# A change to a kernel

A Trainium2 kernel in raw Bass. Each change is traced through the code before it is run; then its result is given, and at the end why.

## The kernel

This version passes the check below. Parts that the changes do not touch are left out, as marked.

~~~python
from contextlib import ExitStack
from typing import Any, NamedTuple
import numpy as np
import concourse.bass as bass
from concourse import mybir
F32 = mybir.dt.float32
F16 = mybir.dt.float16
F32R = mybir.dt.float32r
BF16 = mybir.dt.bfloat16
I16 = mybir.dt.int16
ACT = mybir.ActivationFunctionType
ALU = mybir.AluOpType
AX_X = mybir.AxisListType.X
P = 128
BANK = 512
SLOTS = 4
UNROLL = 4
LN_EPS, RMS_EPS = 1e-5, 1e-6
QK_SCALE = 1.0 / 128.0
QK_LIFT = 32.0
GELU_C0 = float(np.sqrt(2.0 / np.pi))
GELU_C1 = GELU_C0 * 0.044715
ACT_FRAC, W_FRAC = 16.0, 64.0
Q_MIN, Q_MAX = -128.0, 127.0
ROTARY_BASE = 2500
class Batch(NamedTuple):
    base: Any
    off: int
    def plus(self, d):
        return Batch(self.base, self.off + d)
    def inside(self, total):
        return not isinstance(self.base, int) or 0 <= self.base + self.off < total
    def has(self, d):
        return not isinstance(self.base, int) or self.base + self.off - d >= 0
FIRST, SECOND, THIRD = Batch(0, -1), Batch(0, 0), Batch(0, 1)
def done(j):
    return j.base + j.off + 1
def half(j, n):
    return (j.base + j.off) * 2 + n + 1
def landed(j):
    return j.base * (16 // SLOTS) + 16 * (j.off // SLOTS) + 16
def decoder_layer(nc, x, ctx_rows, ctx_cols, wq, wk, wv, wo, w1_cols, b1, w2_cols, b2, tables, out):
    B, T, M = x.shape
    S = ctx_rows.shape[1]
    _, H, D = wq.shape
    HD = H * D
    F = b1.shape[0]
    MC = M // P
    FC = F // P
    SC = 3
    SP = S // SC
    HH = H // 2
    HALF = D // 2
    VW = D + 1
    OH = BANK // VW
    assert S == SC * SP and D == P and HH * T <= BANK and SP <= P and B % UNROLL == 0 and UNROLL % SLOTS == 0
    with ExitStack() as stack:
        def sb(name, shape, dt=F32):
            return stack.enter_context(nc.sbuf_tensor(name, shape, dt))
        def sem(name):
            return stack.enter_context(nc.semaphore(name))
        ident = sb("ident", [P, P])
# ... lines 63 to 99 left out
        xn1 = sb("xn1", [T, M])
        xnT_hi = sb("xnT_hi", [P, MC, T], F32R)
        xnT_lo = sb("xnT_lo", [P, MC, T], F32R)
        sq = sb("sq", [T, 2, HD])
        turn_c = sb("turn_c", [T, 2, HD])
        turn_s = sb("turn_s", [T, 2, HD])
# ... lines 106 to 114 stand in the diff
        oT_lo = sb("oT_lo", [P, H, T], F32R)
        x2 = sb("x2", [T, 2, M])
        xn2 = sb("xn2", [T, M])
        xn2T = sb("xn2T", [P, MC, T])
        ctxT = sb("ctxT", [P, 2, MC, S])
        h_sq = sb("h_sq", [SP, SC * T])
# ... lines 121 to 126 left out
        xq_int = sb("xq_int", [T, M], I16)
        xq = sb("xq", [T, M], BF16)
        xqT = sb("xqT", [P, MC, T], BF16)
        f_int = sb("f_int", [P, FC * T], I16)
        f_q = sb("f_q", [P, FC, T], BF16)
        y_all = sb("y_out", [P, SLOTS, M])
        y_out = y_all[0:T]
        w1_int = sb("w1_int", [P, FC * M], I16)
        w2_int = y_all[:, :, :].rearrange("p a m -> p (a m)").bitcast(I16)
# ... lines 136 to 142 stand in the diff
        oT_ps = psum[:, 2:4, 0:HH * T]
        y_ps = bank(6, M)[0:T]
        xn2T_ps = bank(6, MC * T)
        h_ps = bank(7, SC * T)[0:SP]
# ... lines 147 to 153 stand in the diff
        qkv_in = [sem(f"w{n}{c}_in") for n in "qkv" for c in range(MC)]
        x_landed = [sem(f"x_landed{s}") for s in range(SLOTS)]
        ctx_landed = [sem(f"ctx_landed{s}") for s in range(SLOTS)]
        ctxT_landed = [sem(f"ctxT_landed{s}") for s in range(SLOTS)]
        out_stored = [sem(f"out_stored{s}") for s in range(SLOTS)]
        ident_b_done, const_done, w_hi_done, w_lo_done, wo_done = map(sem, (
# ... lines 160 to 172 stand in the diff
        mv_done = [sem(f"mv_done{n}") for n in range(3)]
        ve_done = [sem(f"ve_done{n}") for n in range(3)]
# ... lines 175 to 182 stand in the diff
            "g_hi_done", "g_lo_done", "ctx_hi_done", "ctx_lo_done"))
        x3b_done, xq_int_done, xq_done, f_q_done, out_done = map(sem, (
# ... lines 185 to 191 stand in the diff
            for i in (FIRST, SECOND, THIRD):
                body(i)
            for n in range(2, UNROLL):
                body(Batch(0, n))
            with eng.Fori(1, end // UNROLL) as turn:
                base = eng.snap(turn * UNROLL)
                for u in range(UNROLL):
                    body(Batch(base, u))
            for n in range(end, B + 3):
                body(Batch(0, n))
        block = stack.enter_context(nc.Block())
        @block.sync
        def _(sp):
            def load_x(j):
                sp.dma_start(x_in[:, j.off % SLOTS, :], x_at(j)).then_inc(x_landed[j.off % SLOTS], 16)
            def load_ctx(j):
                sp.dma_start(ctx_in[:, j.off % 2], ctx_at(j)).then_inc(ctx_landed[j.off % SLOTS], 16)
            def load_ctxT(j):
                sp.dma_start(ctxT[:, j.off % 2], ctx_cols[bass.ds(j.base + j.off, 1)].rearrange(
                    "o (c p) s -> (o p) c s", p=P)).then_inc(ctxT_landed[j.off % SLOTS], 16)
# ... lines 212 to 216 left out
            sp.dma_start(ident[:, :], tables[0:P, 0:P]).then_inc(ident_in, 16)
# ... lines 218 to 222 left out
            sp.dma_start(cos_t[:, :], tables[P:P + T, 0:D]).then_inc(table_in, 16)
            sp.dma_start(sin_t[:, :], tables[P + T:P + 2 * T, 0:D]).then_inc(table_in, 16)
            sp.dma_start(b1_raw[:, :], b1.rearrange("(p c) -> p c", c=FC)).then_inc(b_in, 16)
            sp.dma_start(b2_raw[:, :], b2.rearrange("(o f) -> o f", o=1).broadcast_to([T, M])).then_inc(b_in, 16)
            load_ctx(Batch(0, 0))
            load_ctxT(Batch(0, 0))
            sp.wait_ge(w_lo_done, 3 * MC)
            sp.dma_start(w1_raw, w1_cols).then_inc(w1_in, 16)
            sp.dma_start(w2_raw, w2_cols).then_inc(w2_in, 16)
            sp.dma_start(wo_raw, wo.rearrange("h d m -> d h m")).then_inc(wo_in, 16)
            for n in range(1, SLOTS):
                if n > 1:
                    load_x(Batch(0, n))
# ... lines 236 to 243 stand in the diff
                                 y_out[:, d.off % SLOTS, :]).then_inc(out_stored[d.off % SLOTS], 16)
                nxt = c.plus(2)
                if c.inside(B) and nxt.inside(B):
                    sp.wait_ge(ctx_lo_done, done(c))
                    load_ctx(nxt)
# ... lines 249 to 258 stand in the diff
        def _(pool):
            pool.memset(nhalf[:, :], -0.5).then_inc(const_done, 1)
            pool.memset(ln_eps[:, :], LN_EPS).then_inc(const_done, 1)
            pool.memset(rms_eps[:, :], RMS_EPS / QK_LIFT ** 2).then_inc(const_done, 1)
            pool.memset(v_sb[:, :, D:VW], 1.0).then_inc(const_done, 1)
            pool.memset(pool_cell[:, :], 0.0).then_inc(const_done, 1)
            pool.wait_ge(const_done, 5)
            def carry_wait():
                pool.tensor_tensor(pool_cell[:, :], pool_cell[:, :], pool_cell[:, :], ALU.mult)
# ... lines 268 to 273 left out
            def rms_root(w, j):
                pool.wait_ge(qk_summed[w], done(j))
                pool.tensor_tensor(ms[:, w, :], ss[:, w, :], rms_eps[:, :], ALU.add).then_inc(qk_ms_done[w], 1)
                pool.wait_ge(qk_ms_done[w], done(j))
                pool.tensor_tensor(rms[:, w, :], ms[:, w, :], nhalf[:, 0:H], ALU.pow).then_inc(qk_rms_done[w], 1)
            def split_ctx(j):
                pool.wait_ge(ctx_hi_done, done(j))
                pool.tensor_tensor(ctx_lo[:, :, :], ctx_in[:, j.off % 2], ctx_hi[:, :, :].bitcast(F32),
                                   ALU.subtract).then_inc(ctx_lo_done, 1)
# ... lines 283 to 285 left out
            def mask_later_keys(j):
                pool.wait_ge(exp_done, done(j))
                carry_wait()
                p = p_sb.rearrange("k (h t) -> k h t", h=H)
                pool.affine_select(out=p, in_=p, compare_op=ALU.is_ge, fill=0.0, base=0,
                                   pattern=[[0, H], [1, T]], channel_multiplier=-1).then_inc(p_done, 1)
            def body(i):
                a, b, c, d, n, m = i, i.plus(-1), i.plus(-2), i.plus(-3), i.plus(1), i.plus(2)
                A, B_, C, D_, N, M_ = (j.inside(B) for j in (a, b, c, d, n, m))
                if i is FIRST:
                    root(0, n)
                if B_ and not A:
# ... lines 298 to 307 stand in the diff
                    rms_root(1, a)
                if C:
                    add_b2(c)
                if B_:
                    root(1, b)
                if M_:
                    root(0, m)
            iterations(pool, body)
        @block.vector
        def _(dve):
# ... lines 318 to 364 left out
            def split_wo(n):
                dve.wait_ge(wo_done, 1)
                hs = slice(n * HH, (n + 1) * HH)
                dve.tensor_tensor(wo_lo[:, hs, :], wo_raw[:, hs, :], wo_hi[:, hs, :].bitcast(F32),
                                  ALU.subtract).then_inc(wo_done, 1)
            def normalise_x2(j):
                dve.wait_ge(rstd_done[1], done(j))
                dve.tensor_scalar(xn2[:, :], x2[:, j.off % 2, :], mv[1][:, 0:1], rstd[1][:, 0:1],
                                  ALU.subtract, ALU.mult).then_inc(xn2_done, 1)
            def sum_squares(w, j, hs=slice(0, H)):
                dve.wait_ge(qk_squared[w], done(j))
                return dve.tensor_reduce(ss[:, w, hs], heads(sq[:, w, :])[:, hs, :], AX_X, ALU.add)
            def heads(ap):
                return ap.rearrange("t (h d) -> t h d", h=H)
            def turn_cos(w, j):
                dve.wait_ge(qk_squared[w], done(j))
                dve.tensor_tensor(turn_c[:, w, :].rearrange("t (b h d) -> t b h d", b=2, d=D),
                                  (q_ps, k_ps)[w].rearrange("t b (h d) -> t b h d", d=D),
                                  cos_t[:, :].unsqueeze(1).unsqueeze(1).broadcast_to([T, 2, HH, D]),
                                  ALU.mult).then_inc(cos_done[w], 1)
            def turn_sin(w, j):
                halves = (q_ps, k_ps)[w].rearrange("t b (h two f) -> t (b h) two f", two=2, f=HALF)[:, :, ::-1, :]
                table = sin_t[:, :].rearrange("t (two f) -> t two f", two=2).unsqueeze(1).broadcast_to([T, H, 2, HALF])
                dve.tensor_tensor(turn_s[:, w, :].rearrange("t (h two f) -> t h two f", two=2, f=HALF),
                                  halves, table, ALU.mult).then_inc(sin_done[w], 1)
            def turn(w, j):
# ... lines 391 to 401 stand in the diff
                                         op0=ALU.add, op1=ALU.mult).then_inc(h_u_done, 1)
            def gelu_outer(j):
                dve.wait_ge(tanh_done, done(j))
                dve.scalar_tensor_tensor(out=g[:, :], in0=h_t[:, :], scalar=1.0,
                                         in1=h_ps, op0=ALU.add, op1=ALU.mult).then_inc(g_done, 1)
            def invert_sums(j):
                dve.wait_ge(o_ready, done(j))
                full = H // OH
                rest = H - full * OH
                for ps, hs, nb in ((o_ps[:, 0:full, :], slice(0, full * OH), full),
                                   (o_ps[:, full:full + 1, 0:rest * VW], slice(full * OH, H), 1)):
                    dve.reciprocal(rden[:, hs].rearrange("t (b h) -> t b h", b=nb).unsqueeze(3),
                                   ps.rearrange("t b (h e) -> t b h e", e=VW)[:, :, :, D:VW]).then_inc(rden_done, 1)
            def split_g(j):
                dve.wait_ge(g_hi_done, done(j))
                dve.tensor_tensor(g_lo[:, :, :].rearrange("s c t -> s (c t)"), g[:, :],
                                  g_hi[:, :, :].rearrange("s c t -> s (c t)").bitcast(F32),
                                  ALU.subtract).then_inc(g_lo_done, 1)
            def residual_ctx(j):
                dve.wait_ge(ctxout_ready, done(j))
                dve.scalar_tensor_tensor(out=x3[:, :], in0=ctx_ps, scalar=0.5, in1=x2[:, j.off % 2, :],
                                         op0=ALU.mult, op1=ALU.add).then_inc(x3_done, 1)
                dve.wait_ge(x3_done, done(j))
                layer_stats((2, x3[:, :], j))
            def quantise_x3(j):
                dve.wait_ge(rstd_done[2], done(j))
                dve.tensor_scalar(xq_int[:, :], x3[:, :], mv[2][:, 0:1], rstd[2][:, 0:1],
# ... lines 429 to 439 stand in the diff
                dve.tensor_tensor(oT_lo[:, hs, :].rearrange("p h t -> p (h t)"), oT_ps[:, n, :],
                                  oT_hi[:, hs, :].rearrange("p h t -> p (h t)").bitcast(F32),
                                  ALU.subtract).then_inc(oT_lo_done, 1)
            def clip_hidden(j):
                for n in range(2):
                    dve.wait_ge(f_int_done, half(j, n))
# ... lines 446 to 448 left out
            def residual_attention(j):
                dve.wait_ge(y_ready, done(j))
                dve.tensor_tensor(x2[:, j.off % 2, :], y_ps, x_in[:, j.off % SLOTS, :], ALU.add).then_inc(x2_done, 1)
            def residual_out(j):
                dve.wait_ge(f2_ready, done(j))
                dve.wait_ge(x3b_done, done(j))
                if j.has(SLOTS):
                    dve.wait_ge(out_stored[j.off % SLOTS], landed(j.plus(-SLOTS)))
                dve.scalar_tensor_tensor(out=y_out[:, j.off % SLOTS, :], in0=f2_ps, scalar=1.0 / (ACT_FRAC * W_FRAC),
                                         in1=x3b[:, :], op0=ALU.mult, op1=ALU.add).then_inc(out_done, 1)
            def body(i):
                a, b, c, d, n, m = i, i.plus(-1), i.plus(-2), i.plus(-3), i.plus(1), i.plus(2)
                A, B_, C, D_, N, M_ = (j.inside(B) for j in (a, b, c, d, n, m))
                if i is FIRST:
# ... lines 463 to 469 left out
                    dve.tensor_copy(ident_b[:, :], ident[:, :]).then_inc(ident_b_done, 1)
# ... lines 471 to 473 left out
                if i is SECOND:
                    normalise_x(n)
                    dve.wait_ge(table_in, 32)
                    turn_cos(0, a)
                    turn_sin(0, a)
                    sum_squares(0, a).then_inc(q_summed, 1)
                    split_xnT(n)
                    turn(0, a)
                    sum_squares(1, a).then_inc(k_summed, 1)
# ... lines 483 to 500 stand in the diff
                    layer_stats(x_rows(n))
                    clip_weights(1)
                    fixed_biases()
                if D_:
                    residual_out(d)
# ... lines 506 to 548 stand in the diff
                    wait_x(m)
                if B_:
                    dve.wait_ge(x2_done, done(b))
                if B_ or M_:
                    layer_stats(*([x2_rows(b)] if B_ else []), *([x_rows(m)] if M_ else []))
                if C:
                    clip_hidden(c)
            iterations(dve, body)
        @block.scalar
        def _(act):
            def copy(dst, src):
                return act.activation(dst, src, ACT.Copy)
            def split_projections():
                split_xnT(Batch(0, 0))
                for n in range(3):
                    for c in range(MC):
                        act.wait_ge(qkv_in[n * MC + c], 16)
                        copy(wqkv_hi[:, c, n, :], w_raw[:, c, n, :]).then_inc(w_hi_done, 1)
            def round_weights(n):
                act.wait_ge((w1_in, w2_in)[n], 16)
                act.activation((w1_int[:, :], w2_int)[n], (w1_raw, w2_raw)[n], ACT.Copy,
                               scale=W_FRAC).then_inc(w_int_done, 1)
# ... lines 571 to 580 stand in the diff
                               ACT.Square, scale=1.0 / (D ** 0.5 * QK_LIFT)).then_inc(qk_squared[w], 1)
            def copy_xn2T(j):
                act.wait_ge(xn2T_ready, done(j))
                copy(xn2T[:, :, :].rearrange("p c t -> p (c t)"), xn2T_ps).then_inc(xn2T_copied, 1)
            def softmax_exp(j):
                act.wait_ge(s_ready, done(j))
                act.activation(p_sb[:, :].rearrange("k (b n) -> k b n", b=2), s_ps, ACT.Exp,
                               scale=QK_SCALE / QK_LIFT ** 2).then_inc(exp_done, 1)
            def square_h(j):
                act.wait_ge(h_ready, done(j))
                act.activation(h_sq[:, :], h_ps, ACT.Square, scale=GELU_C1 ** 0.5).then_inc(h_squared, 1)
# ... lines 592 to 594 left out
            def split_g(j):
                act.wait_ge(g_done, done(j))
                copy(g_hi[:, :, :].rearrange("s c t -> s (c t)"), g[:, :]).then_inc(g_hi_done, 1)
            def split_ctx(j):
                act.wait_ge(ctx_landed[j.off % SLOTS], landed(j))
                if j.has(1):
                    act.wait_ge(ctxout_ready, done(j.plus(-1)))
                copy(ctx_hi[:, :, :], ctx_in[:, j.off % 2]).then_inc(ctx_hi_done, 1)
            def copy_v(n, j):
                act.wait_ge(v_ready, half(j, n))
                copy(v_sb[:, n * HH:(n + 1) * HH, 0:D],
                     v_ps[:, n, :].rearrange("t (h d) -> t h d", d=D)).then_inc(v_copied, 1)
            def split_oT(n, j):
                act.wait_ge(oT_ready, half(j, n))
                copy(oT_hi[:, n * HH:(n + 1) * HH, :].rearrange("p h t -> p (h t)"),
                     oT_ps[:, n, :]).then_inc(oT_hi_done, 1)
            def normalise_o(n, j):
                act.wait_ge(rden_done, 2 * done(j))
                for h in range(n * HH, (n + 1) * HH):
# ... lines 614 to 628 stand in the diff
            def hidden(j):
                for c in range(FC):
                    if c % (FC // 2) == 0:
                        act.wait_ge(f_ready, half(j, c // (FC // 2)))
                    last = act.activation(f_int[:, c * T:(c + 1) * T],
                                          f_ps[:, c // (FC // 2), (c % (FC // 2)) * T:(c % (FC // 2) + 1) * T],
                                          ACT.Relu, bias=b1_col[:, c:c + 1], scale=1.0 / W_FRAC)
                    if c % (FC // 2) == FC // 2 - 1:
                        last.then_inc(f_int_done, 1)
            def split_xnT(j):
                act.wait_ge(xnT_ready, done(j))
                copy(xnT_hi[:, :, :].rearrange("p c t -> p (c t)"), xnT_ps).then_inc(xnT_hi_done, 1)
            def body(i):
                a, b, c, d, n, m = i, i.plus(-1), i.plus(-2), i.plus(-3), i.plus(1), i.plus(2)
                A, B_, C, D_, N, M_ = (j.inside(B) for j in (a, b, c, d, n, m))
                if i is FIRST:
                    split_projections()
                    return
                if i is SECOND:
                    square_qk(0, a)
                    square_qk(1, a)
                    copy_v(0, a)
# ... lines 651 to 698 stand in the diff
                    hidden(c)
            iterations(act, body)
        @block.tensor
        def _(pe):
            def split_products(dst, pairs, first=True, last=True):
                terms = [(lh, rh) for l, r in pairs for lh, rh in ((l[0], r[0]), (l[0], r[1]), (l[1], r[0]))]
                for k, (lh, rh) in enumerate(terms):
                    product = pe.matmul(dst, lh, rh, start=first and k == 0, stop=last and k == len(terms) - 1)
                return product
            def project(w, j, ps, ready, only=None):
                for group in ([only] if only is not None else range(HD // BANK),):
                    for c in range(MC):
                        if i_first(j):
                            pe.wait_ge(w_lo_done, w * MC + c + 1)
                        for left, rights in ((xnT_hi, (wqkv_hi, wqkv_lo)), (xnT_lo, (wqkv_hi,))):
                            for n in group:
                                for right in rights:
                                    last = pe.matmul(ps[:, n, :], left[:, c, :], right[:, c, w, n * BANK:(n + 1) * BANK],
# ... lines 717 to 735 stand in the diff
                pe.wait_ge(v_copied, half(j, 1))
                for h in range(H):
                    at = (h % OH) * VW
                    last = pe.matmul(o_ps[:, h // OH, at:at + VW], p_sb[:, h * T:(h + 1) * T], v_sb[:, h, :],
                                     start=h % OH == 0, stop=h % OH == OH - 1 or h == H - 1, skip_group_check=True)
                last.then_inc(o_ready, 1)
            def transpose_o(n, j):
                pe.wait_ge(on_done, half(j, n))
                for h in range(n * HH, (n + 1) * HH):
                    last = pe.transpose(oT_ps[:, n, (h % HH) * T:(h % HH + 1) * T],
                                        on[:, h * D:(h + 1) * D], ident[0:T, 0:T])
                last.then_inc(oT_ready, 1)
            def project_out(heads, j):
                for h in heads:
                    if h % HH == 0:
                        if i_first(j):
                            pe.wait_ge(wo_done, 2 + h // HH)
                        pe.wait_ge(oT_lo_done, half(j, h // HH))
                    last = split_products(y_ps, [((oT_hi[:, h, :], oT_lo[:, h, :]), (wo_hi[:, h, :], wo_lo[:, h, :]))],
# ... lines 755 to 759 left out
            def transpose_rows(dst, src, ready):
                for c in range(MC):
                    last = pe.transpose(dst[:, c * T:(c + 1) * T], src[:, c * P:(c + 1) * P], ident[0:T, 0:T])
                last.then_inc(ready, 1)
            def ctx_hidden(j):
                pe.wait_ge(xn2T_copied, done(j))
                pe.wait_ge(ctxT_landed[j.off % SLOTS], landed(j))
                for c in range(SC):
                    for m in range(MC):
                        last = pe.matmul(h_ps[:, c * T:(c + 1) * T], ctxT[:, j.off % 2, m, c * SP:(c + 1) * SP], xn2T[:, m, :],
                                         start=m == 0, stop=m == MC - 1)
                last.then_inc(h_ready, 1)
            def ctx_out(j):
                pe.wait_ge(g_lo_done, done(j))
                pe.wait_ge(ctx_lo_done, done(j))
                last = split_products(ctx_ps, [((g_hi[:, c, :], g_lo[:, c, :]), (ctx_hi[:, c, :], ctx_lo[:, c, :]))
                                               for c in range(SC)])
                last.then_inc(ctxout_ready, 1)
            def transpose_xq(j):
                pe.wait_ge(xq_done, done(j))
                for m in range(MC):
                    last = pe.transpose(xqT_ps[:, m * T:(m + 1) * T], xq[:, m * P:(m + 1) * P], ident_b[0:T, 0:T])
                last.then_inc(xqT_ready, 1)
            def hidden_units(j):
# ... lines 784 to 786 left out
                for c in range(FC):
                    dst = f_ps[:, c // (FC // 2), (c % (FC // 2)) * T:(c % (FC // 2) + 1) * T]
                    for m in range(MC):
                        last = pe.matmul(dst, w1T[:, m, c, :], xqT[:, m, :], start=m == 0, stop=m == MC - 1)
                    if c % (FC // 2) == FC // 2 - 1:
                        last.then_inc(f_ready, 1)
            def out_units(j):
                for c in range(FC):
                    if c % (FC // 2) == 0:
                        pe.wait_ge(f_q_done, half(j, c // (FC // 2)))
                    last = pe.matmul(f2_ps, f_q[:, c, :], w2T[:, c, :], start=c == 0, stop=c == FC - 1)
                last.then_inc(f2_ready, 1)
            def body(i):
                a, b, c, d, n, m = i, i.plus(-1), i.plus(-2), i.plus(-3), i.plus(1), i.plus(2)
                A, B_, C, D_, N, M_ = (j.inside(B) for j in (a, b, c, d, n, m))
                if i is FIRST:
# ... lines 803 to 854 stand in the diff
                    pe.wait_ge(xn1_done, done(n))
                    if A:
                        pe.wait_ge(v_copied, half(a, 0))
                    transpose_rows(xnT_ps, xn1, xnT_ready)
                if B_:
                    project_out(range(0, HH // 2), b)
                if C:
# ... lines 862 to 869 left out
def tables_of(T, D):
    half = D // 2
# ... lines 872 to 879 left out
def columns_of(ctx_1024, w1, w2):
    B, S, M = ctx_1024.shape
# ... lines 882 to 900 left out
~~~

## The check

Each version is built for the chip and then run in the instruction-level simulator with its race detector on. The run must end, and the outputs must be finite and agree with the reference within bounds. A version can fail by a data race, a semaphore race, a deadlock, NaN or inf, wrong values, a read of memory that it has not written, or a refusal by the build. The simulator fills memory that was never written with NaN and refuses most reads of bytes that still belong to an earlier tile.

## Change 1, to the kernel above

~~~diff
--- before.py
+++ after.py
@@ -106,9 +106,8 @@
         ss = sb("ss", [T, 2, H])
         ms = sb("ms", [T, 2, H])
         rms = sb("rms", [T, 2, H])
-        qkn = sb("qkn", [T, 2, HD])
-        qkT_hi = sb("qkT_hi", [P, 2, H * T], F16)
-        qkT_lo = sb("qkT_lo", [P, 2, H * T], F16)
+        qk16 = sb("qk16", [T, 2, 2, HD], F16)
+        qkT = sb("qkT", [P, 2, 2 * H, T], F16)
         v_sb = sb("v_sb", [T, H, VW])
         rden = sb("rden", [T, H])
         oT_hi = sb("oT_hi", [P, H, T], F32R)
@@ -136,7 +135,6 @@
         psum = stack.enter_context(nc.psum_tensor("psum", [P, 8, BANK], F32))
         def bank(n, width, dt=F32):
             return psum[:, n, 0:width] if dt == F32 else psum[:, n, :].bitcast(dt)[:, 0:width]
-        qT_ps, kT_ps = psum[:, 0:2, 0:HH * T], psum[:, 2:4, 0:HH * T]
         q_ps, k_ps, v_ps = psum[0:T, 4:6, :], psum[0:T, 2:4, :], psum[0:T, 0:2, :]
         s_ps = psum[0:T, 0:2, 0:HH * T]
         o_ps = psum[0:T, 4:7, 0:OH * VW]
@@ -147,7 +145,7 @@
         ctx_ps = bank(7, M)[0:T]
         xqT_ps = bank(7, MC * T, BF16)
         f_ps = psum[:, 4:6, 0:FC // 2 * T]
-        f2_ps = bank(7, M)[0:T]
+        f2_ps = bank(3, M)[0:T]
         xnT_ps = bank(0, MC * T)
         ident_in, table_in, wo_in, w1_in, w2_in, b_in = map(sem, (
             "ident_in", "table_in", "wo_in", "w1_in", "w2_in", "b_in"))
@@ -160,13 +158,15 @@
             "ident_b_done", "const_done", "w_hi_done", "w_lo_done", "wo_done"))
         w_int_done, w_q_done, b_int_done, b_clip_done, b_done = map(sem, (
             "w_int_done", "w_q_done", "b_int_done", "b_clip_done", "b_done"))
-        xnT_ready, q_ready, k_ready, v_ready, qT_ready, kT_ready, s_ready, o_ready = map(sem, (
-            "xnT_ready", "q_ready", "k_ready", "v_ready", "qT_ready", "kT_ready", "s_ready", "o_ready"))
+        xnT_ready, q_ready, k_ready, v_ready, s_ready, o_ready = map(sem, (
+            "xnT_ready", "q_ready", "k_ready", "v_ready", "s_ready", "o_ready"))
         oT_ready, y_ready, xn2T_ready, h_ready, ctxout_ready, xqT_ready, f_ready, f2_ready = map(sem, (
             "oT_ready", "y_ready", "xn2T_ready", "h_ready", "ctxout_ready", "xqT_ready", "f_ready", "f2_ready"))
-        xnT_hi_done, q_squared, k_squared, v_copied, qT_hi_done, kT_hi_done = map(sem, (
-            "xnT_hi_done", "q_squared", "k_squared", "v_copied", "qT_hi_done", "kT_hi_done"))
-        qT_lo_done, kT_lo_done = sem("qT_lo_done"), sem("kT_lo_done")
+        xnT_hi_done, q_squared, k_squared, v_copied, q_hi_done, k_hi_done = map(sem, (
+            "xnT_hi_done", "q_squared", "k_squared", "v_copied", "q_hi_done", "k_hi_done"))
+        q_lo_done, k_lo_done = sem("q_lo_done"), sem("k_lo_done")
+        qT_landed = [sem(f"qT_landed{s}") for s in range(SLOTS)]
+        kT_landed = [sem(f"kT_landed{s}") for s in range(SLOTS)]
         exp_done, p_done, oT_hi_done, xn2T_copied, h_squared, tanh_done, xqT_copied, f_int_done = map(sem, (
             "exp_done", "p_done", "oT_hi_done", "xn2T_copied", "h_squared", "tanh_done", "xqT_copied", "f_int_done"))
         stat_done = [sem(f"stat_done{n}") for n in range(3)]
@@ -175,8 +175,8 @@
         rstd_done = [sem(f"rstd_done{n}") for n in range(3)]
         xn1_done, xnT_lo_done, q_summed, k_summed, q_cos_done, k_cos_done, q_sin_done, k_sin_done, q_turned, k_turned = map(sem, (
             "xn1_done", "xnT_lo_done", "q_summed", "k_summed", "q_cos_done", "k_cos_done", "q_sin_done", "k_sin_done", "q_turned", "k_turned"))
-        q_ms_done, k_ms_done, q_rms_done, k_rms_done, q_normed, k_normed, rden_done, on_done = map(sem, (
-            "q_ms_done", "k_ms_done", "q_rms_done", "k_rms_done", "q_normed", "k_normed", "rden_done", "on_done"))
+        q_ms_done, k_ms_done, q_rms_done, k_rms_done, rden_done, on_done = map(sem, (
+            "q_ms_done", "k_ms_done", "q_rms_done", "k_rms_done", "rden_done", "on_done"))
         oT_lo_done, x2_done, xn2_done, h_u_done, g_done, x3_done = map(sem, (
             "oT_lo_done", "x2_done", "xn2_done", "h_u_done", "g_done", "x3_done"))
         g_hi_done, g_lo_done, ctx_hi_done, ctx_lo_done = map(sem, (
@@ -185,7 +185,8 @@
             "x3b_done", "xq_int_done", "xq_done", "f_q_done", "out_done"))
         qk_summed, qk_turned = (q_summed, k_summed), (q_turned, k_turned)
         cos_done, sin_done = (q_cos_done, k_cos_done), (q_sin_done, k_sin_done)
-        qk_ms_done, qk_rms_done, qk_normed = (q_ms_done, k_ms_done), (q_rms_done, k_rms_done), (q_normed, k_normed)
+        qk_ms_done, qk_rms_done = (q_ms_done, k_ms_done), (q_rms_done, k_rms_done)
+        qk_hi_done, qk_lo_done, qkT_landed = (q_hi_done, k_hi_done), (q_lo_done, k_lo_done), (qT_landed, kT_landed)
         qk_squared = (q_squared, k_squared)
         def iterations(eng, body):
             end = B - UNROLL
@@ -236,8 +237,12 @@
                 else:
                     load_ctx(Batch(0, n))
                     load_ctxT(Batch(0, n))
+            def transpose_qk(w, j):
+                sp.wait_ge(qk_lo_done[w], done(j))
+                sp.dma_start_transpose(qkT[:, w], qk16[:, w].rearrange("t l n -> t (l n)")).then_inc(
+                    qkT_landed[w][j.off % SLOTS], 16)
             def body(i):
-                b, c, d = i.plus(-1), i.plus(-2), i.plus(-3)
+                a, b, c, d = i, i.plus(-1), i.plus(-2), i.plus(-3)
                 if d.inside(B):
                     sp.wait_ge(out_done, done(d))
                     sp.dma_start(out[bass.ds(d.base + d.off, 1)].rearrange("o t m -> (o t) m"),
@@ -249,10 +254,16 @@
                     sp.wait_ge(h_ready, done(c))
                     load_ctxT(nxt)
                 nxt = b.plus(SLOTS)
+                if a.inside(B):
+                    if b.inside(B):
+                        sp.wait_ge(s_ready, done(b))
+                    transpose_qk(0, a)
+                    transpose_qk(1, a)
                 if b.inside(B) and nxt.inside(B):
                     sp.wait_ge(x2_done, done(b))
                     load_x(nxt)
-            iterations(sp, body)
+            for n in range(-1, B + 3):
+                body(Batch(0, n))
             for s in range(SLOTS):
                 sp.wait_ge(out_stored[s], 16 * (B // SLOTS))
         @block.gpsimd
@@ -298,10 +309,10 @@
                     mask_later_keys(b)
                 if C:
                     split_ctx(c)
+                if A:
+                    rms_root(0, a)
                 if B_ and A:
                     mask_later_keys(b)
-                if A:
-                    rms_root(0, a)
                 if C:
                     root(2, c)
                 if A:
@@ -391,11 +402,13 @@
                 dve.wait_ge(cos_done[w], done(j))
                 dve.wait_ge(sin_done[w], done(j))
                 dve.tensor_tensor(turn_c[:, w, :], turn_c[:, w, :], turn_s[:, w, :], ALU.add).then_inc(qk_turned[w], 1)
-            def normalise_k(j):
-                dve.wait_ge(k_turned, done(j))
-                dve.wait_ge(k_rms_done, done(j))
-                dve.tensor_tensor(heads(qkn[:, 1, :]), heads(turn_c[:, 1, :]),
-                                  rms[:, 1, :].unsqueeze(2).broadcast_to([T, H, D]), ALU.mult).then_inc(k_normed, 1)
+            def split_qk(w, j):
+                dve.wait_ge(qk_hi_done[w], done(j))
+                for h in range(H):
+                    at = slice(h * D, (h + 1) * D)
+                    last = dve.scalar_tensor_tensor(out=qk16[:, w, 1, at], in0=turn_c[:, w, at], scalar=rms[:, w, h:h + 1],
+                                                    in1=qk16[:, w, 0, at], op0=ALU.mult, op1=ALU.subtract)
+                last.then_inc(qk_lo_done[w], 1)
             def gelu_inner(j):
                 dve.wait_ge(h_squared, done(j))
                 dve.scalar_tensor_tensor(out=h_t[:, :], in0=h_sq[:, :], scalar=GELU_C0, in1=h_ps,
@@ -429,11 +442,6 @@
                                   ALU.subtract, ALU.mult).then_inc(xq_int_done, 1)
                 dve.wait_ge(xq_int_done, done(j))
                 fixed(xq[:, :], xq_int[:, :]).then_inc(xq_done, 1)
-            def split_qkT(w, j):
-                dve.wait_ge((qT_hi_done, kT_hi_done)[w], done(j))
-                dve.tensor_tensor(qkT_lo[:, w, :].rearrange("p (b n) -> p b n", b=2), (qT_ps, kT_ps)[w],
-                                  qkT_hi[:, w, :].rearrange("p (b n) -> p b n", b=2),
-                                  ALU.subtract).then_inc((qT_lo_done, kT_lo_done)[w], 1)
             def split_oT(n, j):
                 dve.wait_ge(oT_hi_done, half(j, n))
                 hs = slice(n * HH, (n + 1) * HH)
@@ -483,18 +491,13 @@
                     turn_cos(1, a)
                     turn_sin(1, a)
                     turn(1, a)
-                    normalise_k(a)
+                    split_qk(0, a)
+                    split_qk(1, a)
                     clip_weights(0)
                     return
-                if B_:
-                    split_qkT(0, b)
                 if i is THIRD:
                     split_wo(0)
-                if C and A:
-                    normalise_x2(c)
-                if B_:
-                    split_qkT(1, b)
-                if C and not A:
+                if C:
                     normalise_x2(c)
                 if i is THIRD:
                     wait_x(n)
@@ -506,43 +509,43 @@
                 if A:
                     turn_cos(0, a)
                     turn_sin(0, a)
+                if C:
+                    gelu_inner(c)
+                if A:
                     sum_squares(0, a).then_inc(q_summed, 1)
                 if C:
-                    gelu_inner(c)
+                    gelu_outer(c)
+                if A:
+                    turn(0, a)
+                if C:
+                    split_g(c)
                 if N:
                     normalise_x(n)
-                if C:
-                    gelu_outer(c)
-                if A:
-                    turn(0, a)
-                if C:
-                    split_g(c)
                 if A:
                     turn_cos(1, a)
-                if B_:
-                    invert_sums(b)
-                if A:
                     turn_sin(1, a)
+                if C:
+                    residual_ctx(c)
                 if i is THIRD:
                     split_wo(1)
-                if C:
-                    residual_ctx(c)
-                if A:
-                    sum_squares(1, a, slice(0, HH))
+                if A:
+                    sum_squares(1, a).then_inc(k_summed, 1)
+                if B_:
+                    invert_sums(b)
+                if A:
+                    split_qk(0, a)
+                if C:
+                    quantise_x3(c)
                 if B_:
                     split_oT(0, b)
-                if C:
-                    quantise_x3(c)
-                if A:
-                    sum_squares(1, a, slice(HH, H)).then_inc(k_summed, 1)
+                if A:
+                    turn(1, a)
                 if B_:
                     split_oT(1, b)
-                if A:
-                    turn(1, a)
                 if N:
                     split_xnT(n)
                 if A:
-                    normalise_k(a)
+                    split_qk(1, a)
                 if B_:
                     residual_attention(b)
                 if M_:
@@ -571,10 +574,6 @@
             def split_wo():
                 act.wait_ge(wo_in, 16)
                 copy(wo_hi[:, :, :], wo_raw).then_inc(wo_done, 1)
-            def split_qkT(w, j):
-                act.wait_ge((qT_ready, kT_ready)[w], done(j))
-                copy(qkT_hi[:, w, :].rearrange("p (b n) -> p b n", b=2),
-                     (qT_ps, kT_ps)[w]).then_inc((qT_hi_done, kT_hi_done)[w], 1)
             def square_qk(w, j):
                 act.wait_ge((q_ready, k_ready)[w], done(j))
                 act.activation(sq[:, w, :].rearrange("t (b n) -> t b n", b=2), (q_ps, k_ps)[w],
@@ -614,15 +613,17 @@
                     last = act.activation(on[:, h * D:(h + 1) * D], o_ps[:, h // OH, (h % OH) * VW:(h % OH) * VW + D],
                                           ACT.Copy, scale=rden[:, h:h + 1])
                 last.then_inc(on_done, 1)
-            def normalise_q(n, j):
+            def normalise_qk(w, n, j):
                 if n == 0:
-                    act.wait_ge(q_turned, done(j))
-                    act.wait_ge(q_rms_done, done(j))
+                    act.wait_ge(qk_turned[w], done(j))
+                    act.wait_ge(qk_rms_done[w], done(j))
+                    if j.has(1):
+                        act.wait_ge(qkT_landed[w][(j.off - 1) % SLOTS], landed(j.plus(-1)))
                 for h in range(n * HH, (n + 1) * HH):
-                    last = act.activation(qkn[:, 0, h * D:(h + 1) * D], turn_c[:, 0, h * D:(h + 1) * D],
-                                          ACT.Copy, scale=rms[:, 0, h:h + 1])
+                    last = act.activation(qk16[:, w, 0, h * D:(h + 1) * D], turn_c[:, w, h * D:(h + 1) * D],
+                                          ACT.Copy, scale=rms[:, w, h:h + 1])
                 if n == 1:
-                    last.then_inc(q_normed, 1)
+                    last.then_inc(qk_hi_done[w], 1)
             def copy_xqT(j):
                 act.wait_ge(xqT_ready, done(j))
                 copy(xqT[:, :, :].rearrange("p c t -> p (c t)"), xqT_ps).then_inc(xqT_copied, 1)
@@ -651,48 +652,46 @@
                     copy_v(1, a)
                     split_xnT(n)
                     round_weights(0)
-                    normalise_q(0, a)
-                    normalise_q(1, a)
+                    normalise_qk(0, 0, a)
+                    normalise_qk(0, 1, a)
+                    normalise_qk(1, 0, a)
+                    normalise_qk(1, 1, a)
                     round_weights(1)
                     return
-                if B_:
-                    split_qkT(0, b)
                 if i is THIRD:
                     split_wo()
-                if B_:
-                    split_qkT(1, b)
+                if C:
+                    split_ctx(c)
                 if A:
                     square_qk(0, a)
-                if B_ and not A:
-                    softmax_exp(b)
                 if C:
                     copy_xn2T(c)
-                    split_ctx(c)
-                if B_ and A:
-                    softmax_exp(b)
-                if C:
                     square_h(c)
                     tanh_h(c)
-                if C:
                     split_g(c)
                 if A:
                     square_qk(1, a)
+                if B_:
+                    softmax_exp(b)
+                if A:
+                    normalise_qk(0, 0, a)
+                    normalise_qk(0, 1, a)
+                    copy_v(0, a)
                 if B_:
                     normalise_o(0, b)
                     normalise_o(1, b)
+                if A:
+                    copy_v(1, a)
+                if B_:
                     split_oT(0, b)
-                if A:
-                    copy_v(0, a)
-                    normalise_q(0, a)
-                if B_:
                     split_oT(1, b)
                 if N:
                     split_xnT(n)
                 if C:
                     copy_xqT(c)
                 if A:
-                    copy_v(1, a)
-                    normalise_q(1, a)
+                    normalise_qk(1, 0, a)
+                    normalise_qk(1, 1, a)
                 if C:
                     if isinstance(c.base, int) and c.base + c.off == 0:
                         act.wait_ge(b_done, 2)
@@ -717,19 +716,12 @@
                                                      start=c == 0 and left is xnT_hi and right is wqkv_hi,
                                                      stop=c == MC - 1 and left is xnT_lo)
                     last.then_inc(ready, 1)
-            def transpose_qk(w, j):
-                pe.wait_ge(qk_normed[w], done(j))
+            def scores(j):
+                pe.wait_ge(qT_landed[j.off % SLOTS], landed(j))
+                pe.wait_ge(kT_landed[j.off % SLOTS], landed(j))
                 for h in range(H):
-                    last = pe.transpose((qT_ps, kT_ps)[w][:, h // HH, (h % HH) * T:(h % HH + 1) * T],
-                                        qkn[:, w, h * D:(h + 1) * D], ident[0:T, 0:T])
-                last.then_inc((qT_ready, kT_ready)[w], 1)
-            def scores(j):
-                pe.wait_ge(qT_lo_done, done(j))
-                pe.wait_ge(kT_lo_done, done(j))
-                for h in range(H):
-                    at = slice(h * T, (h + 1) * T)
                     last = split_products(s_ps[:, h // HH, (h % HH) * T:(h % HH + 1) * T],
-                                          [((qkT_hi[:, 1, at], qkT_lo[:, 1, at]), (qkT_hi[:, 0, at], qkT_lo[:, 0, at]))])
+                                          [((qkT[:, 1, h, :], qkT[:, 1, H + h, :]), (qkT[:, 0, h, :], qkT[:, 0, H + h, :]))])
                 last.then_inc(s_ready, 1)
             def weigh_values(j):
                 pe.wait_ge(p_done, done(j))
@@ -803,52 +795,43 @@
                     pe.wait_ge(ident_in, 16)
                 if A:
                     pe.wait_ge(xnT_lo_done, done(a))
-                if B_ and i is not THIRD:
-                    pe.wait_ge(v_copied, half(b, 1))
-                    transpose_qk(0, b)
-                    transpose_qk(1, b)
                 if i is THIRD:
                     pe.wait_ge(q_sin_done, done(b))
                 if A:
                     if a.has(3):
                         pe.wait_ge(f_int_done, half(a.plus(-3), 1))
                     project(0, a, q_ps, q_ready)
-                if i is THIRD:
-                    pe.wait_ge(v_copied, half(b, 1))
-                    transpose_qk(0, b)
-                    pe.wait_ge(k_sin_done, done(b))
-                    transpose_qk(1, b)
                 if D_:
                     out_units(d)
-                if B_ and not A:
-                    scores(b)
                 if C:
                     pe.wait_ge(xn2_done, done(c))
                     transpose_rows(xn2T_ps, xn2, xn2T_ready)
-                if B_ and A:
+                    ctx_hidden(c)
+                if D_:
+                    pe.wait_ge(out_done, done(d))
+                if i is THIRD:
+                    pe.wait_ge(k_sin_done, done(b))
+                if A:
+                    project(1, a, k_ps, k_ready)
+                if B_:
+                    pe.wait_ge(v_copied, half(b, 1))
                     scores(b)
                 if C:
-                    if c.has(1):
-                        pe.wait_ge(out_done, done(c.plus(-1)))
-                    ctx_hidden(c)
-                if A:
-                    project(1, a, k_ps, k_ready)
+                    ctx_out(c)
+                if A:
+                    if B_:
+                        pe.wait_ge(exp_done, done(b))
+                    project(2, a, v_ps, v_ready, only=0)
                 if B_:
                     if A:
                         pe.wait_ge(q_sin_done, done(a))
                     weigh_values(b)
-                if C:
-                    ctx_out(c)
-                if A:
-                    if B_:
-                        pe.wait_ge(exp_done, done(b))
-                    project(2, a, v_ps, v_ready, only=0)
+                if A:
+                    project(2, a, v_ps, v_ready, only=1)
                 if B_:
                     if A:
                         pe.wait_ge(k_sin_done, done(a))
                     transpose_o(0, b)
-                if A:
-                    project(2, a, v_ps, v_ready, only=1)
                 if B_:
                     transpose_o(1, b)
                 if N:
~~~

### Trace

1. Hunks in order.
- SBUF: `qkn`, `qkT_hi`, `qkT_lo` go. `qk16 [T,2,2,HD]` and `qkT [P,2,2*H,T]`, both F16, come.
- PSUM: `qT_ps`/`kT_ps` (banks 0-3) go. `f2_ps` moves from bank 7 to bank 3.
- Semaphores: `qT/kT_ready`, `qT/kT_hi/lo_done`, `q/k_normed` go. `q/k_hi_done`, `q/k_lo_done` and four `qT_landed` plus four `kT_landed` come.
- SP: `transpose_qk` issues two `dma_start_transpose`, and the loop is unrolled from -1 to B+2.
- Pool: `rms_root(0, a)` moves ahead of `mask_later_keys(b)`.
- DVE: `split_qk` replaces `normalise_k` and `split_qkT`; the body is reordered.
- ACT: `normalise_qk(w, n, j)` replaces `normalise_q`; the body is reordered, with `copy_v(0, a)` now ahead of `normalise_o`.
- PE: the transposes of q and k go, `scores` waits for the DMAs, and `project(2, a, ..., only=0)` moves ahead of `weigh_values(b)`.

2. `qk16` and `qkT` lifetimes. ACT writes the high half after `qk_turned`, `qk_rms_done` and, from batch 1, `qkT_landed[w][(j.off - 1) % SLOTS]`. DVE writes the low half after `qk_hi_done`. SP transposes after `qk_lo_done`. So both halves are written before the DMA reads them, and the next high write waits until that DMA has landed. Could the DMA overwrite `qkT` while scores of the previous batch read it? `sp.wait_ge(s_ready, done(b))` closes that.

3. Landing counts. Batch 0 waits 16 on slot 0. Batch 4, as base 4 and off 0, waits 4*4+0+16 = 32 on slot 0, its second increment. ACT at batch 4 asks for batch 3: slot (-1)%4 = 3, value 16 + 16*(-1) + 16 = 16, which is right. The slot's next DMA is four batches later, behind `s_ready`, so increments do not mix. SP's unrolled integers give the same values, and -1 to B+2 matches the old trip list.

4. Legality of the transpose. It is issued from SP, has a 2-byte dtype, writes SBUF, and stays on one queue. The Trainium skill's DMA page requires HWDGE, a 2-byte dtype, an SBUF destination and a partition count that is a multiple of 16. It warns only of transposing streams on different queues; here there is one. The value of T is not printed, so the multiple-of-16 rule cannot be computed; nothing printed contradicts it. 2*HD is 2H blocks of D = P, which fits `[P, 2H, T]`.

5. `split_qk` operands: in0 is F32 SBUF, scalar a `[T,1]` F32, in1 F16 SBUF, all from partition 0. `turn_c` was written by DVE itself, but ACT waited for `qk_turned` and DVE waits for ACT's `qk_hi_done`, so the read is ordered. `rms` is rewritten by Pool only after the next `qk_summed`, which DVE issues after this `split_qk`. Sound.

6. Bank 3 for `f2_ps`. Before `out_units(d)` the bank held `oT_ps` of the previous trip. DVE runs `split_oT(1, b)` before `split_xnT(n)`, and PE waits `xnT_lo_done` at the head of the next trip. With no A in the tail, the order rests on the second half of `project_out`, whose call is left out. Afterwards `pe.wait_ge(out_done, done(d))` stands before `project(1, a, k_ps, ...)` and before `transpose_o`, so `residual_out` has read the bank. Bank 7 is now h, ctx and xqT only; `ctx_ps` is written after `g_lo_done`, hence after the last read of `h_ps`.

7. Banks 0 and 1. `scores(b)` waits `v_copied` for `half(b, 1)`, and `xnT_ps` was read before `xnT_lo_done`. `project(2, a, ..., only=0)` writes bank 0 after `exp_done` of b, and `only=1` comes later still. PSUM reuse is closed.

8. `v_sb` is one buffer: `v_sb = sb("v_sb", [T, H, VW])`, with no slot index. PE reads all of it in `weigh_values(b)`: `v_sb[:, h, :]` for h over H. ACT writes heads 0 to HH-1 in `copy_v(0, a)`, whose only wait is `act.wait_ge(v_ready, half(j, n))`. Does anything make that write wait for the reads of batch b?

9. Trip THIRD, a = 1, b = 0. PE runs: `project(1, 1)`, `scores(0)`, a wait for `exp_done` >= 1, `project(2, 1, ..., only=0)`, which raises `v_ready` to 3, then a wait for `q_sin_done` >= 2, then `weigh_values(0)` with its waits for `p_done` and `v_copied`, then `only=1`. ACT runs: `softmax_exp(0)`, `normalise_qk(0, 0, 1)`, `normalise_qk(0, 1, 1)`, `copy_v(0, 1)` at `v_ready` >= half(1,0) = 3, then `normalise_o(0, 0)`. Value 3 is reached before `weigh_values(0)` is issued.

10. Other paths into ACT before that copy. `normalise_qk(0, ...)` waits `q_turned`, `q_rms_done` and `qT_landed` of batch 0. `q_turned` comes from DVE `turn(0, 1)`, which precedes `invert_sums`. `q_rms_done` comes from Pool `rms_root(0, 1)`; when A and B hold it now precedes `mask_later_keys(0)`. `qT_landed` precedes `scores`. None follows `o_ready`. The wait that does, `rden_done` in `normalise_o`, now stands after `copy_v(0, a)`.

11. The old order had two closures: `weigh_values(b)` preceded `project(2, ..., only=0)` on PE, and ACT ran `normalise_o` first. Both are gone. `copy_v(1, a)` is still safe, since `only=1` follows `weigh_values` on PE and ACT has passed `rden_done`. So heads 0 to HH-1 alone are exposed.

12. Which side tends to come first? `weigh_values(0)` needs `p_done`, and Pool masks only after `exp_done`. The copy needs only v half 0, also after `exp_done`. Either order is possible, and either leaves two engines unordered on the same SBUF bytes. The same pair recurs every trip with A and B.

13. Deadlock. DVE's wait in `residual_ctx(c)` is met by PE `ctx_out(c)`, which needs `scores(b)`, whose landings belong to the previous trip. DVE's `invert_sums(b)` needs the mask, which follows `rms_root(0, a)`, fed by `sum_squares(0, a)` earlier in DVE. `out_done(d)` needs `out_units(d)`, already issued on PE. SP's waits for `s_ready` and `qk_lo_done` hold back nothing of the same trip. No cycle in the printed lines.

14. Weighing. Build legality, counts, PSUM banks and the DMA handshakes hold as far as printed. The unordered pair on `v_sb`, ACT `copy_v(0, a)` against PE `weigh_values(b)`, exists on every schedule from the third trip. Batch 0 could also be weighted with batch 1's values, but the race detector should report the pair first. The forecast is a data race.

Verdict before the run: it fails with a data race (chance of passing: 4 in 100).

### Result

The version failed with a data race.

~~~text
RaceCondition: Single-core race (core 0)
READ(v_sb) without proper synchronization with prior op WRITE(v_sb) which is Activation instruction #43, but this READ is only synchronized with Activation instructions through #34.
Prior Instruction I-2007 : ACT Activation wait:S[v_ready]>=3 out=[dt.float32@v_sb_set:[[1032, 112], [129, 4], [1, 128]]] in=[dt.float32@psum_set:[[4096, 112], [1, 512]], 0, 1, 0] func=ActivationFunctionType.Copy  update:S[v_copied]++1
Current Instruction I-2989 :  PE Matmult wait:S[v_copied]>=2 out=[dt.float32@psum_set+2048:[[4096, 112], [1, 129]]] in=[dt.float32@v_sb_set:[[1032, 112], [1, 129]], dt.float32@w_raw_set+3072:[[6144, 112], [1, 112]]] start_tensor_calc=True stop_tensor_calc=False tile_size=(128, 128) tile_position=(0, 0) 
~~~

## Trying a fix

Steps 8 to 11 found this. I-2007, waiting `v_ready` >= 3, is `copy_v(0, 1)` writing four heads of `v_sb`; I-2989 is `weigh_values(0)`, waiting `v_copied` >= 2. The copy must follow `normalise_o`'s `rden_done` wait; PE's early projection can stay.

~~~diff
--- before.py
+++ after.py
@@ -677,9 +677,9 @@
                     normalise_qk(0, 0, a)
                     normalise_qk(0, 1, a)
-                    copy_v(0, a)
                 if B_:
                     normalise_o(0, b)
                     normalise_o(1, b)
                 if A:
+                    copy_v(0, a)
                     copy_v(1, a)
                 if B_:
~~~

`rden_done` of batch b follows `o_ready`, hence every `v_sb` read of `weigh_values(b)`, so both copies now come after them. `weigh_values(b)` needs only batch b's copies, and the wait on `half(a, 0)` comes later on PE, so no cycle arises. The counts of `v_copied` are unchanged. The first run stopped in trip THIRD, so a race in later trips or a left-out line may still show, but the printed handshakes hold. Chance of passing: 85 in 100.

The patched version passed the check.

The pass confirms that the moved copy ends the reported race and that no fault lay hidden behind it in the simulator; the patched version was not run on a chip. It cures the fault and gives up the copy's place ahead of `normalise_o`. "The copy must follow `normalise_o`'s `rden_done` wait" is too strong: issuing `weigh_values(b)` before the `only=0` projection on PE would order the pair through `v_ready`.

## Why change 1 failed

With one `v_sb` for all batches, a write for the next batch needs a wait that follows the last read for the previous one. The rule is the Trainium skill's architecture page: engines synchronise only through semaphores, and unsynced access to the same memory is a real hazard. Before change 1, PE's issue order and ACT's `normalise_o` each gave that order. A chip would be exposed too: batch 0 could be weighted with batch 1's values.

The trace in hindsight. The forecast was right, by the right cause. Steps 8 to 10 decided it, and they hold.

Step 4's "It warns only of" is narrower than the DMA page, which also warns of remote writes beside a transpose; the printed code shows none. Step 4 left T open; the message's 112 partitions settle it as 7*16.

Step 6 rested on the left-out half of `project_out` for the tail. The pass of the patched version, with the transposes and `f2_ps` as change 1 left them, shows that the simulator accepts the orders argued in steps 2 to 7 and 13.

To carry over. When a reorder touches the writer of a single-buffered operand, its last reader or the work that releases the writer, on any engine, check that some chain of waits and queue order still puts the next write after the last read of the old contents. One such chain is enough.
